# A change to a kernel

A Trainium2 kernel in raw Bass. Each change is traced through the code before it is run; then its result is given, and at the end why.

## The inputs

The reference program's inputs, by name, type and shape:

~~~text
L0_attn_hidden: float32 [4, 512, 256]
L0_attn_time_decay: float32 [256]
L0_attn_time_first: float32 [256]
L0_attn_time_mix_key: float32 [1, 1, 256]
L0_attn_time_mix_value: float32 [1, 1, 256]
L0_attn_time_mix_receptance: float32 [1, 1, 256]
L0_attn_Wk: float32 [256, 256]
L0_attn_Wv: float32 [256, 256]
L0_attn_Wr: float32 [256, 256]
L0_attn_Wo: float32 [256, 256]
L0_ffn_w_router: float32 [16, 256]
L0_ffn_w_gate: float32 [16, 256, 256]
L0_ffn_w_up: float32 [16, 256, 256]
L0_ffn_w_down: float32 [16, 256, 256]
~~~

## The kernel

This version passes the check below. Parts that the changes do not touch are left out, as marked.

~~~python
import concourse.bass as bass
from concourse import mybir
from contextlib import ExitStack
BATCH, SEQ, D = 4, 512, 256
E, TOPK = 16, 4
P = 128
C = D // P
TOK = BATCH * SEQ
T = TOK // P
TB = SEQ // P
ROWS = TOK * TOPK
UNIT = 2 * P
LEVELS = ROWS // (E * P)
# ... lines 14 to 21 stand in the diff
IDLE = LEVELS
IDLE_ROW = E * PLACE + LEVELS * P
ODD = 2 * E * PLACE
GROUPS = T // 2
# ... lines 26 to 32 stand in the diff
    ALU = mybir.AluOpType
# ... lines 34 to 45 stand in the diff
            return ctx.enter_context(nc.sbuf_tensor(name, shape, dt))
        def sem(name):
            return ctx.enter_context(nc.semaphore(name))
        wdn = sb("wdn", [P, C, E, D])
        wgu = sb("wgu", [P, E, C, 2 * D])
        kv = sb("kv", [P, 2, C, TOK])
        kT, vT = kv[:, 0], kv[:, 1]
        y4 = kv[:, :, :, :].rearrange("p a c n -> p (a c) n")
        rT = sb("rT", [P, C, TOK])
        woT = sb("woT", [P, C, D])
        ident = sb("ident", [P, P])
        vec = sb("vec", [P, 5 * C])
# ... lines 58 to 66 stand in the diff
        XG = 4
# ... lines 68 to 74 stand in the diff
            return arena[:, at[0] - n:at[0]]
        xnT = carve(XNT).rearrange("p (c b s) -> p c b s", c=C, b=BATCH)
# ... lines 77 to 86 stand in the diff
        num = carve(SEQ + 1)
        den = carve(SEQ + 1)
        args = carve(3 * SEQ).rearrange("p (a s) -> p a s", a=3)
# ... lines 90 to 105 stand in the diff
                n *= s
            v = scr_of[0][:, scr_at[0]:scr_at[0] + n]
            scr_at[0] += n
            assert scr_at[0] <= scr_end[0]
            if len(shape) == 1:
                return v
            names = "abc"[:len(shape)]
            return v.rearrange(f"p ({' '.join(names)}) -> p {' '.join(names)}", **dict(zip(names, shape)))
# ... lines 114 to 119 left out
        base = [scratch(E) for _ in range(BATCH + 1)]
# ... lines 121 to 126 left out
        before, ones = (scratch(P // 2).bitcast(f16) for _ in range(2))
        by_expert = scratch(2, E)
        spill_end, spill = (by_expert[:, n, :] for n in range(2))
# ... lines 130 to 136 stand in the diff
        sel = sel_flat.rearrange("p (t e) -> p t e", t=T)
        rsum, rinv, wsum, winv = (scratch(T) for _ in range(4))
# ... lines 139 to 145 left out
        ps = ctx.enter_context(nc.psum_tensor("ps", [P, 8, 512], f32))
        B_XT, B_G, B_HT, B_Y, B_R = 0, 1, 5, 6, 7
        XT_BANK = [B_XT, B_HT]
        LAST_Y_BANK = [(B_Y, B_XT), (B_HT, B_G)]
        XN_BANK = [(B_XT, B_Y), (B_HT, B_G + 3)]
        logits = ps[:, B_R, 0:T * E].rearrange("p (t e) -> p t e", t=T)
# ... lines 152 to 165 stand in the diff
        xn_ready = [sem(f"xn_ready{b}") for b in range(BATCH)]
        xnt_psum, xnt_ready = sem("xnt_psum"), sem("xnt_ready")
        zcol = sem("zcol")
        mix_ready = sem("mix_ready")
        decay_ready = sem("decay_ready")
        proj_psum, proj_out = sem("proj_psum"), sem("proj_out")
        logits_ready, z_ready, ez_ready = sem("logits_ready"), sem("z_ready"), sem("ez_ready")
        sel_ready, count_ready = sem("sel_ready"), sem("count_ready")
        place_ready, due_known = sem("place_ready"), sem("due_known")
        x_out = [sem(f"x_out{i}") for i in range(4)]
        tiles_out = sem("tiles_out")
        slots_known, weights_ready = sem("slots_known"), sem("weights_ready")
# ... lines 178 to 184 stand in the diff
        last_y_psum, last_y_ready = sem("last_y_psum"), sem("last_y_ready")
        args_ready, exps_ready = sem("args_ready"), sem("exps_ready")
# ... lines 187 to 193 stand in the diff
            sem("acc_ready"), sem("silu_ready"), sem("s_psum"), sem("s_ready"), sem("res_ready"))
        ffn_times_s = sem("ffn_times_s")
        AGAIN = range(GROUPS, 2 * GROUPS - 1)
        def finished(m):
            return m + (1 if m < GROUPS - 1 else 2)
        def uses(m):
            return 1 + m // RINGS
# ... lines 201 to 205 left out
        def tiles(i):
            if i < E // 2:
                return [(2 * i % (E // 2) + j, 2 * i // (E // 2)) for j in range(2)]
            if i < E:
                return [(i, j) for j in range(2)]
            return [(2 * i % E + j, 2 * i // E) for j in range(2)]
        def experts(i):
            return tuple(e for e, _ in tiles(i))
# ... lines 214 to 227 stand in the diff
            def level(k):
                if k < BLOCKS:
                    with eng.If(blocks > FIRST // 2 + k):
                        body(FIRST + 2 * k)
                        body(FIRST + 2 * k + 1)
                        level(k + 1)
            level(0)
# ... lines 235 to 267 left out
        def _(sp):
            for b in range(BATCH):
                sp.dma_start(x_sb[:, b * TB:(b + 1) * TB, :], x_v[:, b]).then_inc(x_in_s[b], 16)
            sp.dma_start(woT[:, :, :], woT_in.rearrange("(c p) n -> p c n", p=P)).then_inc(wo_in, 16)
            sp.dma_start(wdn[:, :, :, :].rearrange("p c e n -> p (c e n)"), wd_in).then_inc(wdn_in, 16)
            for k in range(2):
                ee = slice(k * LEVELS, (k + 1) * LEVELS)
# ... lines 275 to 310 stand in the diff
                sp.dma_start(out_v[:, tiles_of(m)], acc[:, q].rearrange("p (t n) -> p t n", t=2)).then_inc(out_stored[q], 16)
            sp.wait_ge(due_known, 1)
            for level in range(2):
                tiles_due = sp.value_load(due[0:1, level:level + 1], min_val=1, max_val=T)
                sp.wait_ge(tiles_out, tiles_due)
                if level == 0:
# ... lines 317 to 320 left out
                    sp.wait_ge(mix_ready, BATCH * 3)
                    load(2)
                    load(3)
# ... lines 324 to 369 stand in the diff
            for m in range(RINGS, GROUPS):
                sp.wait_ge(out_stored[m % RINGS], 16 * ring_uses(m))
# ... lines 372 to 377 stand in the diff
        @block.gpsimd
        def _(pool):
            done = [0]
            def link(ins):
                done[0] += 1
                ins.then_inc(pool_step, 1)
                pool.wait_ge(pool_step, done[0])
            link(pool.memset(ident[:, :], 0.0))
            pool.affine_select(out=ident[:, :], in_=ident[:, :], compare_op=ALU.not_equal, fill=1.0,
                               base=0, pattern=[[-1, P]], channel_multiplier=1).then_inc(consts, 1)
            pool.memset(mhalf, -0.5).then_inc(consts, 1)
            link(pool.memset(keep, 1.0))
            pool.memset(keep[:, :, 0:1], 0.0).then_inc(consts, 1)
            pool.memset(ones, 1.0).then_inc(consts, 1)
            pool.memset(ones16, 1.0).then_inc(consts, 1)
            link(pool.memset(before, 1.0))
            pool.affine_select(out=before, in_=before, compare_op=ALU.is_gt, fill=0.0,
                               base=0, pattern=[[1, P]], channel_multiplier=-1).then_inc(consts, 1)
# ... lines 396 to 402 stand in the diff
            for b in range(BATCH):
                t = slice(b * TB, (b + 1) * TB)
# ... lines 405 to 408 left out
            def tile_stored(t):
                pool.wait_ge(x_out[t % 4], 16 * TOPK * (t // 4 + 1))
                pool.sem_inc(tiles_out, 1)
# ... lines 412 to 463 stand in the diff
                act.dma_start(dst, src).then_inc(route_in, 16)
            for w, src in enumerate((wkT_in, wvT_in, wrT_in)):
                act.dma_start(wT[w], src.rearrange("(c p) n -> p c n", p=P)).then_inc(proj_in, 16)
            def load_experts(i):
                act.wait_ge(more_known, 1)
                act.wait_ge(up_psum, i - E // 2 + 1 if i < NEED + 4 else i - 3)
                for a in range(2):
                    n = 2 * (i - NEED) + a
                    expert = act.value_load(more_expert[0:1, n:n + 1], min_val=0, max_val=E - 1)
                    act.dma_start(wgu[:, more_spaces(i)[a]].rearrange("p c n -> p (c n)"),
                                  wgu_in[bass.ds(expert, 1)].rearrange("a p n -> p (a n)")).then_inc(more_loaded[i % 4], 16)
# ... lines 475 to 510 left out
            for b in range(BATCH):
                for w in range(3):
                    for c in range(C):
# ... lines 514 to 519 left out
                        else:
                            nc.scalar.copy(dst, src).then_inc(proj_out, 1)
# ... lines 522 to 526 left out
            def evac_x(i):
                act.wait_ge(xt_psum, i + 1)
                wait(act, up_psum, i - 1)
                nc.scalar.copy(xTg[:, i % 2].rearrange("p c t -> p (c t)"), ps[:, XT_BANK[i % 2], :]).then_inc(xt_ready, 1)
            def silu(i, par):
# ... lines 532 to 541 stand in the diff
            def silu_acc(m):
                act.wait_ge(acc_ready, finished(m))
                nc.scalar.activation(acc[:, m % RINGS, :], acc[:, m % RINGS, :], ACT.Silu).then_inc(silu_ready, 1)
            def begin(i):
# ... lines 546 to 557 left out
                if i == 2:
# ... lines 559 to 571 stand in the diff
                end(units - 1)
# ... lines 573 to 579 stand in the diff
            def optional_from(units):
                if units == NP:
                    drain(units)
                    return
                if units == FIRST:
                    with act.If(blocks > units // 2):
                        two_more(units)
                    with act.Else():
                        drain(units)
                else:
                    with act.If(blocks <= units // 2):
                        drain(units)
                    with act.Else():
                        two_more(units)
            def two_more(units):
                end(units - 1)
                begin(units)
                end(units)
                begin(units + 1)
                optional_from(units + 2)
            for i in range(FIRST):
# ... lines 601 to 607 stand in the diff
                    end(i)
            optional_from(FIRST)
# ... lines 610 to 615 left out
            for j in range(2):
                act.wait_ge(acc_ready, GROUPS + j)
# ... lines 618 to 623 left out
        def _(pe):
# ... lines 625 to 686 left out
            def between1(n):
                if n == 1:
# ... lines 689 to 695 stand in the diff
            project(2)
            count_ended()
            project(3)
            def transpose_x(i):
                pe.wait_ge(xg_in[i % XG], 32 * (i // XG + 1))
                wait(pe, xt_ready, i - 1)
# ... lines 702 to 706 left out
            def gate_up(i, par, spaces):
                pe.wait_ge(xt_ready, i + 1)
                pieces = [(spaces[0], 0, UNIT)] if spaces[0] == spaces[1] else [(e, a * P, P) for a, e in enumerate(spaces)]
                for half, free, done in ((0, sg_ready, gate_psum), (1, h_ready, up_psum)):
                    wait(pe, free, i - 1)
                    for e, first, n in pieces:
                        for h in range(C):
                            at_n = half * D + h * P
# ... lines 715 to 772 left out
            def drain(units):
                end(units - 1)
                gate_up_more(units - 1)
                for n in range(2):
                    down_last(n, units - 2 + n, n, down_weights(units - 2 + n))
                for n in range(LATE_S, GROUPS):
                    project_out(n, LATE_S_BANK[n - LATE_S])
            def optional_from(units):
                if units == NP:
                    drain(units)
                    return
                if units == FIRST:
                    with pe.If(blocks > units // 2):
                        two_more(units)
                    with pe.Else():
                        drain(units)
                else:
                    with pe.If(blocks <= units // 2):
                        drain(units)
                    with pe.Else():
                        two_more(units)
            def two_more(units):
                end(units - 1)
                begin(units)
                end(units)
                begin(units + 1)
                optional_from(units + 2)
            for i in range(FIRST):
                if i == 1:
                    pe.wait_ge(proj_out, BATCH * 3 * C)
# ... lines 803 to 809 stand in the diff
            optional_from(FIRST)
        @block.vector
        def _(dve):
            V = nc.vector
            done = [0]
            def link(ins):
                done[0] += 1
                ins.then_inc(dve_step, 1)
                dve.wait_ge(dve_step, done[0])
            def inner(a, n=E):
                return a.unsqueeze(2).to_broadcast([a.shape[0], a.shape[1], n])
# ... lines 821 to 868 left out
            flat = lambda a: a.rearrange("p a b -> p (a b)")
# ... lines 870 to 872 left out
            def choose(b):
                tt = slice(b * TB, (b + 1) * TB)
# ... lines 875 to 888 left out
                V.tensor_tensor(sel[:, tt], gt[:, tt], eq[:, tt], ALU.add).then_inc(sel_ready, 1)
            dve.wait_ge(consts, N_CONSTS)
            dve.wait_ge(decay_ready, 1)
            V.tensor_scalar(decay[:, :], decay[:, :], -1.0, None, ALU.mult)
            over = lambda a, n=TB: a.unsqueeze(1).to_broadcast([P, n, E])
            def places_of(b):
                tt = slice(b * TB, (b + 1) * TB)
# ... lines 896 to 905 stand in the diff
                for level in range(2):
                    ins = V.tensor_tensor(below[0:1, level], pos[0:1].rearrange("p t e -> p e t"),
# ... lines 908 to 927 left out
            dve.wait_ge(sel_ready, BATCH)
            V.tensor_tensor(z, lg, inner(m8[:, :, 0]), ALU.subtract).then_inc(z_ready, 1)
# ... lines 930 to 934 left out
            by_slot = lambda a: a.unsqueeze(2).to_broadcast([P, T, TOPK, E])
            def row_weights():
# ... lines 937 to 944 stand in the diff
                link(V.tensor_tensor(wsel, prob, sel, ALU.mult))
                link(V.tensor_reduce(wsum, wsel, X, ALU.add))
                link(V.reciprocal(winv, wsum))
                link(V.tensor_tensor(coef, wsel, inner(winv), ALU.mult))
# ... lines 949 to 954 stand in the diff
                link(V.tensor_scalar(ntr, ntilei, ODD - P, None, ALU.bitwise_and))
                link(V.tensor_scalar(spill, ntr, float(-LEVELS * P), 0.0, ALU.add, ALU.max))
# ... lines 957 to 960 left out
                V.tensor_scalar(ended[:, 1], ended[:, 0], of_expert[:, 1:2], None, ALU.mult).then_inc(ended_ready, 1)
            def due_in_time():
# ... lines 963 to 965 left out
                link(V.tensor_reduce(late_f, most, X, ALU.max))
# ... lines 967 to 985 stand in the diff
                link(V.tensor_scalar(c, c, 1, None, ALU.logical_shift_right))
# ... lines 987 to 992 stand in the diff
            mixed(2, 2)
# ... lines 994 to 998 left out
            def hidden(i, par):
                dve.wait_ge(sg_ready, i + 1)
                dve.wait_ge(up_psum, i + 1)
# ... lines 1002 to 1007 stand in the diff
                k, v, r = kT[:, c, cols], vT[:, c, cols], rT[:, c, cols]
                w, first = decay[:, c:c + 1], vec[:, C + c:C + c + 1]
# ... lines 1010 to 1040 left out
                elif part == "end":
                    link(V.tensor_tensor(ta, ta, tb, ALU.mult))
# ... lines 1043 to 1051 stand in the diff
                        t = 2 * g + j
                        a, y = acc[:, q, j * D:(j + 1) * D], y4[:, k, (2 * q + j) * D:(2 * q + j + 1) * D]
# ... lines 1054 to 1059 left out
                ins.then_inc(acc_ready, 1)
            def gated(m):
                q, g = m % RINGS, m % GROUPS
                dve.wait_ge(silu_ready, finished(m))
# ... lines 1064 to 1066 left out
                dve.wait_ge(xre_in[q], 16 * uses(m))
                V.tensor_tensor(acc[:, q], acc[:, q], xre[:, q], ALU.add).then_inc(res_ready, 1)
            more_tiles()
# ... lines 1070 to 1076 stand in the diff
                for m in GATED_AT.get(i, ()):
                    gated(m)
# ... lines 1079 to 1089 stand in the diff
            gated(5)
            gated(6)
            last = GROUPS - 1
            q = last % RINGS
            dve.wait_ge(out_stored[q], 16 * ring_uses(last - RINGS))
            def last_tile(j, slots=range(TOPK)):
# ... lines 1096 to 1102 stand in the diff
                    else:
                        ins = V.scalar_tensor_tensor(out=a, in0=y, scalar=coef4[:, t, k:k + 1], in1=a, op0=ALU.mult, op1=ALU.add)
                    if k < TOPK - 1:
                        link(ins)
                    else:
                        ins.then_inc(acc_ready, 1)
            def last_gated(j):
                dve.wait_ge(silu_ready, last + j + 1)
                dve.wait_ge(s_ready, GROUPS)
                a = acc[:, q, j * D:(j + 1) * D]
                link(V.tensor_tensor(a, a, rT[:, j, 2 * last * P:2 * (last + 1) * P], ALU.mult))
# ... lines 1114 to 1122 stand in the diff
                    summed(m)
                    gated(m)
# ... lines 1125 to 1147 left out
~~~

## The check

Each version is built for the chip and then run in the instruction-level simulator with its race detector on. The run must end, and the outputs must be finite and agree with the reference within bounds. A version can fail by a data race, a semaphore race, a deadlock, NaN or inf, wrong values, a read of memory that it has not written, or a refusal by the build. The simulator fills memory that was never written with NaN and refuses most reads of bytes that still belong to an earlier tile. The race detector takes semaphore waits and drains, with what follows from them, as order. Queue order serves between TensorE's matmuls and transposes, except in the row-tile case below; on another engine it does not order a compute instruction's write after an earlier compute instruction's read, whatever the distance. It also counts as data races, when nothing orders them, two engines on one PSUM bank and 32-partition quadrant, reads included; two matmuls from different row tiles of one tiling mode into one bank and quadrant; and two Pool instructions in which different Q7 cores both read or both write the same 16 partitions, the cores being counted from each operand's start partition. A wait on an engine's compute instruction covers its earlier compute instructions. Most reads of SBUF or PSUM bytes last written under another tensor's name are refused, padding included.

## Change 1, to the kernel above

~~~diff
--- before.py
+++ after.py
@@ -14,8 +14,10 @@
 NEED = LEVELS * E // 2
 MORE = 3 * 16
 FIRST = NEED + 2
-LAG = 6
-LEAVING = 2 * (NEED + LAG - FIRST)
+ROW = D + E
+SLOTS = 6
+WIDE = 3 * SLOTS
+JUNK = 1 + ROWS
 NP = NEED + MORE // 2
 BLOCKS = (NP - FIRST) // 2
 PLACE = TOK + P
@@ -26,7 +28,7 @@
 LN_EPS = 1e-5
 NEG_INF = -1e38
 AHEAD_MAX = 34.5
-assert LEVELS == 4 and NEED == 32 and C == 2 and NP % 2 == 0
+assert LEVELS == 4 and NEED == 32 and C == 2 and NP % 2 == 0 and WIDE < FIRST - 2
 def rwkv_times_moe(nc, x_in, vec_in, wkT_in, wvT_in, wrT_in, woT_in, wrouT_in, wgu_in, wd_in, out):
     f32, i32 = mybir.dt.float32, mybir.dt.int32
     f16 = mybir.dt.float16
@@ -34,12 +36,12 @@
     ACT = mybir.ActivationFunctionType
     X = mybir.AxisListType.X
     places = IDLE_ROW + IDLE * P
-    x_rows = nc.dram_tensor("x_rows", [places, D], f32, kind="Internal").ap()
-    y_rows = nc.dram_tensor("y_rows", [places, D], f32, kind="Internal").ap()
+    x_rows = nc.dram_tensor("x_rows", [places, ROW], f32, kind="Internal").ap()
+    y_tok = nc.dram_tensor("y_tok", [JUNK + (LEVELS * E + 4) * P, D], f32, kind="Internal").ap()
     x_v = x_in.rearrange("b (t p) d -> p b t d", p=P)
     out_order = lambda a: a.rearrange("b (t p) d -> p (b t) d", p=P)
     out_v = out_order(out)
-    y_bits = y_rows.bitcast(i32)
+    y_groups = y_tok.bitcast(i32)[1:JUNK].rearrange("(p t s) d -> p t s d", t=T, s=TOPK)
     ctx = ExitStack()
     with ctx:
         def sb(name, shape, dt=f32):
@@ -58,9 +60,13 @@
         decay = sb("decay", [P, C])
         place = sb("place", [P, T, TOPK], i32)
         row_end = sb("row_end", [1, E], i32)
-        zeros = sb("zeros", [P, D])
+        zeros = sb("zeros", [P, ROW])
         more_expert = sb("more_expert", [1, MORE], i32)
-        more_row = sb("more_row", [1, LEAVING + MORE], i32)
+        more_row = sb("more_row", [1, MORE], i32)
+        more_of = sb("more_of", [P, MORE])
+        beyond = sb("beyond", [P, LEVELS, E])
+        junk_more = sb("junk_more", [P, 2, 2])
+        by_e = sb("by_e", [P, E])
         due = sb("due", [1, 2], i32)
         used = sb("used", [1, 12], i32)
         coef4 = sb("coef4", [P, T, TOPK])
@@ -68,7 +74,7 @@
         XNT = C * BATCH * (SEQ + 1)
         MIXN = C * SEQ
         RINGS = 4
-        arena = sb("arena", [P, XNT + 6 * MIXN + 3 * C * D + 2 * D])
+        arena = sb("arena", [P, XNT + 6 * MIXN + 3 * C * D + 2 * D + 607])
         at = [0]
         def carve(n):
             at[0] += n
@@ -77,10 +83,16 @@
         mix = [[carve(MIXN).rearrange("p (c s) -> p c s", c=C) for _ in range(3)] for _ in range(2)]
         wT = [carve(C * D).rearrange("p (c n) -> p c n", c=C) for _ in range(3)]
         at[0] = 0
-        xg_own = carve(2 * 2 * D).rearrange("p (b j n) -> p b j n", b=2, j=2)
+        unit_rows = lambda: carve(2 * ROW).rearrange("p (j n) -> p j n", j=2)
+        xg_first = unit_rows()
         xTg = carve(2 * C * UNIT).rearrange("p (b c t) -> p b c t", b=2, c=C)
+        send_at = carve(2 * NP).bitcast(i32).rearrange("p (u j) -> p u j", j=2)
+        picked = carve(2 * E).rearrange("p (j e) -> p j e", j=2)
+        sent, unsent = carve(2), carve(2)
+        at[0] = XNT // 2
+        xg = [xg_first] + [unit_rows() for _ in range(XG - 1)]
+        assert at[0] <= XNT
         sg = carve(2 * C * UNIT).rearrange("p (b n) -> p b n", b=2)
-        xg_mid = carve(2 * 2 * D).rearrange("p (b j n) -> p b j n", b=2, j=2)
         hT = carve(2 * C * UNIT).rearrange("p (b h t) -> p b h t", b=2, h=C)
         ysb = carve(2 * 2 * D).rearrange("p (b j n) -> p b j n", b=2, j=2)
         mrun = carve(SEQ + 1)
@@ -90,16 +102,19 @@
         ta = carve(SEQ)
         tb = carve(SEQ)
         xre = carve(RINGS * 2 * D).rearrange("p (q n) -> p q n", q=RINGS)
-        xg = [xg_own[:, 0], xg_own[:, 1], xg_mid[:, 0], xg_mid[:, 1]]
-        assert len(xg) == XG
         wrou = sb("wrou", [P, C, E])
-        x_sb = wgu[:, E - LEVELS:E].rearrange("p e c n -> p (e c n)").rearrange("p (t n) -> p t n", n=D)
+        not_first = wgu[:, E // 2:].rearrange("p e c n -> p (e c n)")
+        x_at = E // 2 * C * 2 * D - T * ROW
+        x_row = not_first[:, x_at:].rearrange("p (t n) -> p t n", n=ROW)
+        x_sb, to_rows = x_row[:, :, 0:D], x_row[:, :, D:ROW].bitcast(i32)
         LATE = RINGS * 2 * D
         late = sb("late", [P, LATE])
         acc = late[:, :].rearrange("p (q n) -> p q n", q=RINGS)
         lgT = vT[0:E, 1, :].rearrange("e (b s) -> e b s", b=BATCH)
-        scr_of = [wgu[:, E - 2 * LEVELS:E - LEVELS].rearrange("p e c n -> p (e c n)")]
-        scr_at, scr_end = [0], [T * D]
+        y_at = [ysb[:, 0], ysb[:, 1]] + [acc[:, q].rearrange("p (j n) -> p j n", j=2) for q in range(RINGS)]
+        assert len(y_at) == SLOTS
+        scr_of = [not_first]
+        scr_at, scr_end = [0], [x_at]
         def scratch(*shape):
             n = 1
             for s in shape:
@@ -130,7 +145,7 @@
         on_diag, of_expert = scratch(2, E)[0:E], scratch(2)[0:E]
         ended = scratch(2 * MORE // 2).bitcast(f16)[0:E, :].rearrange("e (q n) -> e q n", q=2)
         iota_more, row_base, skipped = (scratch(MORE) for _ in range(3))
-        leaving_rows = scratch(LEAVING)
+        row_at, rows_upto, junk = scratch(T), scratch(LEVELS, E), scratch(LEVELS, E)
         scr_of[0], scr_at[0], scr_end[0] = late, 0, LATE
         prob, slot, keep, z = (scratch(T, E) for _ in range(4))
         sel_flat = scratch(T * E // 2).bitcast(f16)
@@ -152,14 +167,14 @@
         LG_BANK = [B_G, B_G + 1, B_XT, B_Y]
         COUNT_BANK = [B_HT, B_XT, B_Y, B_HT]
         prefix = [ps[:, COUNT_BANK[b], 0:(TB + 1) * E].rearrange("p (t e) -> p t e", t=TB + 1) for b in range(BATCH)]
-        more_ps = ps[0:1, B_R, 0:2 * MORE].rearrange("p (q n) -> p q n", q=2)
+        more_ps = ps[:, B_R, 0:2 * MORE].rearrange("p (q n) -> p q n", q=2)
         x_in_s = [sem(f"x_in{b}") for b in range(BATCH)]
         route_in, proj_in, wo_in = sem("route_in"), sem("proj_in"), sem("wo_in")
         wgu_in_s, wdn_in = [sem(f"wgu_in{i}") for i in range(2 + E // 2)], sem("wdn_in")
         more_loaded = [sem(f"more_loaded{i}") for i in range(4)]
         zeros_ready, zeros_stored, ends_known = sem("zeros_ready"), sem("zeros_stored"), sem("ends_known")
         consts = sem("consts")
-        N_CONSTS = 13
+        N_CONSTS = 17
         var_ready, rstd_ready, nbias_ready = sem("var_ready"), sem("rstd_ready"), sem("nbias_ready")
         lg_psum, lg_ready, lg_copied = sem("lg_psum"), sem("lg_ready"), sem("lg_copied")
         unmix_ready, shift_ready = sem("unmix_ready"), sem("shift_ready")
@@ -178,7 +193,8 @@
         ended_ready, more_psum, more_known = sem("ended_ready"), sem("more_psum"), sem("more_known")
         pool_turn = sem("pool_turn")
         xg_in = [sem(f"xg_in{i}") for i in range(XG)]
-        y_out = [sem(f"y_out{i}") for i in range(2)]
+        send_known = sem("send_known")
+        y_out = [sem(f"y_out{i}") for i in range(SLOTS)]
         xt_psum, xt_ready = sem("xt_psum"), sem("xt_ready")
         gate_psum, up_psum, sg_ready, h_ready = sem("gate_psum"), sem("up_psum"), sem("sg_ready"), sem("h_ready")
         y_psum, y_ready = sem("y_psum"), sem("y_ready")
@@ -187,7 +203,7 @@
         wkv_ready = sem("wkv_ready")
         dve_step, pool_step = sem("dve_step"), sem("pool_step")
         y_in = [sem(f"y_in{i}") for i in range(RINGS)]
-        y_last_in = [sem(f"y_last_in{i}") for i in range(2 * TOPK)]
+        y_last_in = [sem(f"y_last_in{i}") for i in range(4)]
         xre_in = [sem(f"xre_in{i}") for i in range(RINGS)]
         out_stored = [sem(f"out_stored{i}") for i in range(RINGS)]
         acc_ready, silu_ready, s_psum, s_ready, res_ready = (
@@ -214,14 +230,17 @@
         def rows(i, j):
             e, level = tiles(i)[j]
             return e * PLACE + level * P
+        def slot_of(i):
+            return i % SLOTS if i < WIDE else i % 2
+        def sent_before(i, slot):
+            return 32 * sum(slot_of(n) == slot for n in range(i))
         def more_spaces(i):
             return 2 * (i % 4), 2 * (i % 4) + 1
         def wait(eng, s, value):
             if not isinstance(value, int) or value > 0:
                 eng.wait_ge(s, value)
         def units_used(eng):
-            return (eng.value_load(used[0:1, 0:1], min_val=FIRST // 2, max_val=NP // 2),
-                    eng.value_load(used[0:1, 1:2], min_val=FIRST - LAG, max_val=NP - LAG))
+            return eng.value_load(used[0:1, 0:1], min_val=FIRST // 2, max_val=NP // 2)
         def again(eng):
             return eng.value_load(used[0:1, 5:6], min_val=0, max_val=1)
         def optional(eng, blocks, body):
@@ -275,36 +294,43 @@
                 sp.dma_start(wgu[:, ee].rearrange("p e c n -> p e (c n)"),
                              wgu_in[ee].rearrange("e p n -> p e n")).then_inc(wgu_in_s[k], 16)
             sp.wait_ge(zeros_ready, 1)
-            sp.dma_start(x_rows[IDLE_ROW:].rearrange("(p t) d -> p t d", p=P), zeros[:, :].unsqueeze(1).to_broadcast([P, IDLE, D])
+            sp.dma_start(x_rows[IDLE_ROW:].rearrange("(p t) d -> p t d", p=P), zeros[:, :].unsqueeze(1).to_broadcast([P, IDLE, ROW])
                          ).then_inc(zeros_stored, 16)
             sp.wait_ge(ends_known, 1)
             for e in range(E):
                 end = sp.value_load(row_end[0:1, e:e + 1], min_val=0, max_val=E * PLACE - P)
                 sp.dma_start(x_rows[bass.ds(end, P), :], zeros[:, :]).then_inc(zeros_stored, 16)
+            def rows_free(i):
+                wait(sp, xt_psum, i - XG + 1)
+                wait(sp, send_known, i - XG + 1)
             def load(i):
-                wait(sp, xt_psum, i - XG + 1)
+                rows_free(i)
                 for j in range(2):
                     sp.dma_start(xg[i % XG][:, j, :], x_rows[rows(i, j):rows(i, j) + P, :]).then_inc(xg_in[i % XG], 16)
-            def store_y(i):
-                sp.wait_ge(y_ready, i + 1)
+            def load_more(i):
+                rows_free(i)
                 for j in range(2):
-                    sp.dma_start(y_rows[rows(i, j):rows(i, j) + P, :], ysb[:, i % 2, j, :]).then_inc(y_out[i % 2], 16)
-            def tile_row(n):
-                return sp.value_load(more_row[0:1, n], min_val=LEVELS * P, max_val=places - P)
-            def load_more(i):
-                wait(sp, xt_psum, i - XG + 1)
-                for j in range(2):
-                    n = LEAVING + 2 * (i - NEED) + j
-                    row = tile_row(slice(n, n + 1))
+                    n = 2 * (i - NEED) + j
+                    row = sp.value_load(more_row[0:1, n:n + 1], min_val=LEVELS * P, max_val=places - P)
                     sp.dma_start(xg[i % XG][:, j, :], x_rows[bass.ds(row, P), :]).then_inc(xg_in[i % XG], 16)
-            def store_more(ready, value, par, j, row):
-                sp.wait_ge(ready, value)
-                sp.dma_start(y_rows[bass.ds(row, P), :], ysb[:, par, j, :]).then_inc(y_out[par], 16)
             def load_x(m):
                 q = m % RINGS
                 if m >= RINGS:
                     sp.wait_ge(res_ready, finished(m - RINGS))
                 sp.dma_start(xre[:, q].rearrange("p (t n) -> p t n", t=2), out_order(x_in)[:, tiles_of(m)]).then_inc(xre_in[q], 16)
+            def rows_ready(units):
+                for n in range(SLOTS):
+                    sp.wait_ge(y_out[n], sent_before(units, n))
+            def y_ring(q):
+                return y4[:, :, 2 * q * D:2 * (q + 1) * D].bitcast(i32).rearrange("p s (t d) -> p t s d", t=2)
+            def load_y(m):
+                q = m % RINGS
+                if m < RINGS:
+                    sp.wait_ge(wkv_ready, C * (q + 1))
+                else:
+                    sp.wait_ge(acc_ready, finished(m - RINGS))
+                for j in range(2):
+                    sp.dma_start(y_ring(q)[:, j], y_groups[:, 2 * (m % GROUPS) + j]).then_inc(y_in[q], 16)
             def store(m):
                 q = m % RINGS
                 sp.wait_ge(res_ready, finished(m))
@@ -324,46 +350,42 @@
                     sp.wait_ge(slots_known, 1)
                     sp.wait_ge(more_known, 1)
                     once_more = again(sp)
-                    first = sp.value_load(used[0:1, 6:7], min_val=0, max_val=2 * (NP - FIRST))
+                    all_sent = sp.value_load(used[0:1, 3:4], min_val=32 * (FIRST - WIDE) // 2, max_val=32 * NP // 2)
+            Y_AT = {24: 0, 25: 1, 26: 2, 29: 3, 30: 4}
             for i in range(XG, NEED):
                 if i == E:
                     sp.wait_ge(tiles_out, T)
                 load(i)
-                if i >= LAG:
-                    store_y(i - LAG)
                 if i == E // 2:
                     sp.wait_ge(proj_out, BATCH * 3 * C)
                     for m in range(RINGS):
                         load_x(m)
+                if i in Y_AT:
+                    rows_ready(E if Y_AT[i] < 3 else E * 3 // 2)
+                    load_y(Y_AT[i])
             load_more(NEED)
-            store_y(NEED - LAG)
             store(0)
             load_x(RINGS)
             load_more(NEED + 1)
-            store_y(NEED - LAG + 1)
-            def step(i):
-                load_more(i)
-                for j in range(2):
-                    n = 2 * (i - FIRST) + j
-                    store_more(y_ready, i - LAG + 1, i % 2, j, tile_row(slice(n, n + 1)))
-            blocks, low = units_used(sp)
-            optional(sp, blocks, step)
-            last_rows = [tile_row(bass.ds(first + n, 1)) for n in range(2 * LAG - 4, 2 * LAG)]
-            for n in range(LAG):
-                par = (FIRST - LAG + n) % 2
-                for j in range(2):
-                    row = tile_row(bass.ds(first + (2 * n + j), 1)) if n < LAG - 2 else last_rows[2 * (n - LAG + 2) + j]
-                    if n < LAG - 2:
-                        store_more(y_ready, low + n + 1, par, j, row)
-                    else:
-                        store_more(last_y_ready, 2 * (n - LAG + 2) + j + 1, par, j, row)
-                if 0 < n <= 3:
-                    store(n)
-                    load_x(n + RINGS)
+            blocks = units_used(sp)
+            optional(sp, blocks, load_more)
+            for m in range(1, 4):
+                store(m)
+                load_x(m + RINGS)
+            rows_ready(NEED)
+            load_y(5)
+            load_y(6)
+            last = GROUPS - 1
+            q = last % RINGS
+            sp.wait_ge(acc_ready, finished(last - RINGS))
+            for par in range(2):
+                sp.wait_ge(y_out[par], all_sent)
+            for j in range(2):
+                for n in range(2):
+                    k = slice(2 * n, 2 * n + 2)
+                    sp.dma_start(y_ring(q)[:, j, k], y_groups[:, 2 * last + j, k]).then_inc(y_last_in[2 * j + n], 16)
             for m in range(4, 7):
                 store(m)
-            last = GROUPS - 1
-            q = last % RINGS
             for j in range(2):
                 sp.wait_ge(res_ready, last + j + 1)
                 sp.dma_start(out_v[:, 2 * last + j, :], acc[:, q, j * D:(j + 1) * D]).then_inc(out_stored[q], 16)
@@ -372,6 +394,7 @@
             with sp.If(once_more > 0):
                 for m in AGAIN:
                     load_x(m)
+                    load_y(m)
                     store(m)
                 for m in AGAIN[-RINGS:]:
                     sp.wait_ge(out_stored[m % RINGS], 16 * ring_uses(m))
@@ -396,7 +419,9 @@
             for dst, pattern, first, chan in ((iota_more, [[P, MORE]], 0, 0), (row_base, [[P, MORE]], LEVELS * P, 1),
                                               (srow, [[1, TOPK]], 1, 0), (most_due, [[P, 3]], 2 * P, 0),
                                               (base[0], [[PLACE, E]], 1, 0), (limits, [[P, 2], [PLACE, E]], P + 1, 0),
-                                              (leaving_rows, [[PLACE, LEAVING]], (E - LEAVING) * PLACE + (LEVELS - 1) * P, 0)):
+                                              (row_at, [[TOPK, T]], 0, T * TOPK), (rows_upto, [[P, LEVELS], [PLACE, E]], 1, 1),
+                                              (junk, [[P, LEVELS * E]], JUNK, 1),
+                                              (junk_more[:, :], [[P, 4]], JUNK + LEVELS * E * P, 1), (by_e[:, :], [[1, E]], 0, 0)):
                 pool.iota(dst, pattern, base=first, channel_multiplier=chan,
                           allow_small_or_imprecise_dtypes=True).then_inc(consts, 1)
             pool.wait_ge(consts, N_CONSTS)
@@ -412,52 +437,53 @@
             for t in range(T):
                 pool.wait_ge(place_ready, t // TB + 1)
                 for s in range(TOPK):
-                    pool.indirect_dma_start(out=x_rows, in_=x_sb[:, t, :], in_offset=None,
+                    pool.indirect_dma_start(out=x_rows, in_=x_row[:, t, :], in_offset=None,
                                             out_offset=bass.IndirectOffsetOnAxis(ap=place[:, t, s:s + 1], axis=0),
                                             bounds_check=last_row, oob_is_err=False).then_inc(x_out[t % 4], 16)
                     if s == TOPK // 2 - 1 and t > 1:
                         tile_stored(t - 2)
             tile_stored(T - 2)
             tile_stored(T - 1)
-            def rows_ready(units):
-                for par in range(2):
-                    pool.wait_ge(y_out[par], units)
-            def load_slot(q, j, t, k, done):
-                at_n = (2 * q + j) * D
-                pool.indirect_dma_start(out=y4[:, k, at_n:at_n + D].bitcast(i32), out_offset=None, in_=y_bits,
-                                        in_offset=bass.IndirectOffsetOnAxis(ap=place[:, t, TOPK - 1 - k:TOPK - k], axis=0)
-                                        ).then_inc(done, 16)
-            def load_rows(m):
-                q = m % RINGS
-                if m < RINGS:
-                    pool.wait_ge(wkv_ready, C * (q + 1))
+            last_y_row = pool.to_reg(JUNK + (LEVELS * E + 4) * P - 1)
+            def send_tile(i, j):
+                pool.indirect_dma_start(out=y_tok, in_=y_at[slot_of(i)][:, j, :], in_offset=None,
+                                        out_offset=bass.IndirectOffsetOnAxis(ap=send_at[:, i, j:j + 1], axis=0),
+                                        bounds_check=last_y_row, oob_is_err=False).then_inc(y_out[slot_of(i)], 16)
+            def send(i):
+                pool.wait_ge(send_known, i + 1)
+                pool.wait_ge(y_ready, i + 1)
+                for j in range(2):
+                    send_tile(i, j)
+            def drain(units):
+                pool.wait_ge(send_known, units)
+                for n in range(2):
+                    for j in range(2):
+                        pool.wait_ge(last_y_ready, 2 * n + j + 1)
+                        send_tile(units - 2 + n, j)
+            def optional_from(units):
+                if units == NP:
+                    drain(units)
+                    return
+                if units == FIRST:
+                    with pool.If(blocks > units // 2):
+                        two_more(units)
+                    with pool.Else():
+                        drain(units)
                 else:
-                    pool.wait_ge(acc_ready, finished(m - RINGS))
-                for j in range(2):
-                    for k in range(TOPK):
-                        load_slot(q, j, 2 * (m % GROUPS) + j, k, y_in[q])
-            rows_ready(32 * (E // 2))
-            for m in range(3):
-                load_rows(m)
-            rows_ready(32 * (E * 3 // 4))
-            load_rows(3)
-            load_rows(4)
-            pool.wait_ge(slots_known, 1)
-            scattered = pool.value_load(used[0:1, 3:4], min_val=32 * (FIRST // 2), max_val=32 * (NP // 2))
-            once_more = again(pool)
-            rows_ready(32 * (NEED // 2))
-            load_rows(5)
-            load_rows(6)
-            last = GROUPS - 1
-            pool.wait_ge(acc_ready, finished(last - RINGS))
-            for par in range(2):
-                pool.wait_ge(y_out[par], scattered)
-            for j in range(2):
-                for k in range(TOPK):
-                    load_slot(last % RINGS, j, 2 * last + j, k, y_last_in[TOPK * j + k])
-            with pool.If(once_more > 0):
-                for m in AGAIN:
-                    load_rows(m)
+                    with pool.If(blocks <= units // 2):
+                        drain(units)
+                    with pool.Else():
+                        two_more(units)
+            def two_more(units):
+                send(units - 2)
+                send(units - 1)
+                optional_from(units + 2)
+            for i in range(FIRST - 2):
+                send(i)
+                if i == E:
+                    pool.wait_ge(slots_known, 1)
+                    blocks = units_used(pool)
+            optional_from(FIRST)
         @block.scalar
         def _(act):
             for dst, src in ((vec[:, :], vec_in), (wrou[:, :, :], wrouT_in.rearrange("(c p) n -> p c n", p=P))):
@@ -532,10 +558,12 @@
                 act.wait_ge(gate_psum, i + 1)
                 wait(act, h_ready, i - 1)
                 nc.scalar.activation(sg[:, par], ps[:, B_G + 2 * par, :], ACT.Silu).then_inc(sg_ready, 1)
-            def evac_y(i, par, scattered):
+            def evac_y(i):
                 act.wait_ge(y_psum, i + 1)
-                wait(act, y_out[par], scattered)
-                nc.scalar.copy(ysb[:, par].rearrange("p j n -> p (j n)"), ps[:, B_Y, :]).then_inc(y_ready, 1)
+                if i == 2:
+                    act.wait_ge(weights_ready, 1)
+                wait(act, y_out[slot_of(i)], sent_before(i, slot_of(i)))
+                nc.scalar.copy(y_at[slot_of(i)].rearrange("p j n -> p (j n)"), ps[:, B_Y, :]).then_inc(y_ready, 1)
             def evac_s(n, bank=B_R):
                 act.wait_ge(s_psum, n + 1)
                 nc.scalar.copy(rT[:, :, 2 * n * P:2 * (n + 1) * P], ps[:, bank, :].rearrange("p (c s) -> p c s", c=C)).then_inc(s_ready, 1)
@@ -559,13 +587,15 @@
                     act.wait_ge(more_known, 1)
                 if i == E // 2:
                     act.wait_ge(tiles_out, T)
+                if i == 1 + LEVELS:
+                    act.wait_ge(tiles_out, 1)
                 if 2 <= i < 2 + LEVELS:
                     load_expert(E // 2 + i - 2)
                 elif E // 2 <= i < E // 2 + LEVELS:
                     load_expert(i + LEVELS)
             def end(i):
                 if i > 1:
-                    evac_y(i - 2, i % 2, 32 * ((i - 2) // 2))
+                    evac_y(i - 2)
                 if i in S_AT:
                     evac_s(S_AT[i])
             def drain(units):
@@ -573,7 +603,7 @@
                 silu(units - 1, (units - 1) % 2)
                 for n in range(2):
                     par = n % 2
-                    act.wait_ge(y_out[par], 32 * (units // 2 - 1))
+                    act.wait_ge(y_out[par], sent_before(units - 2, par))
                     for j in range(2):
                         act.wait_ge(last_y_psum, 2 * n + j + 1)
                         nc.scalar.copy(ysb[:, par, j, :], ps[:, LAST_Y_BANK[n][j], j * D:(j + 1) * D]).then_inc(last_y_ready, 1)
@@ -601,7 +631,7 @@
                 begin(i)
                 if i == NEED - 2:
                     act.wait_ge(slots_known, 1)
-                    blocks, _ = units_used(act)
+                    blocks = units_used(act)
                     once_more = again(act)
                     loads = [act.value_load(used[0:1, n:n + 1], min_val=32, max_val=32 * (NP - NEED) // 4) for n in (11, 7)]
                 if i < FIRST - 1:
@@ -689,7 +719,7 @@
                     count_rows(3)
             def count_ended():
                 pe.wait_ge(ended_ready, 1)
-                nc.tensor.matmul(more_ps, ones[0:E, 0:1], ended, start=True, stop=True).then_inc(more_psum, 1)
+                nc.tensor.matmul(more_ps, ones[0:E, :], ended, start=True, stop=True).then_inc(more_psum, 1)
             count_rows(0)
             project(0, between0)
             project(1, between1)
@@ -803,7 +833,7 @@
                 if i == NEED - 2:
                     pe.wait_ge(more_known, 1)
                     pe.wait_ge(slots_known, 1)
-                    blocks, _ = units_used(pe)
+                    blocks = units_used(pe)
                 begin(i)
                 if i < FIRST - 1:
                     end(i)
@@ -896,10 +926,12 @@
                 dve.wait_ge(count_ready, b + 1)
                 V.tensor_tensor(pos[:, tt], prefix[b][:, 0:TB, :], over(base[b]), ALU.add)
                 link(V.tensor_tensor(base[b + 1], prefix[b][:, TB, :], base[b], ALU.add))
+                V.tensor_tensor_scan(flat(slot[:, tt]), flat(keep[:, tt]), flat(sel[:, tt]), 0.0, ALU.mult, ALU.add)
                 link(V.tensor_tensor(chosen_pos[:, tt], pos[:, tt], sel[:, tt], ALU.mult))
                 for t in range(b * TB, (b + 1) * TB):
                     ins = V.max(k8[:, t, :], chosen_pos[:, t, :])
                 link(ins)
+                V.tensor_tensor(to_rows[:, tt], slot[:, tt], inner(row_at[:, tt]), ALU.add)
                 V.tensor_scalar(place[:, tt, :], k8[:, tt, 0:TOPK], -1.0, None, ALU.add).then_inc(place_ready, 1)
             def levels_due():
                 V.tensor_scalar(row_end[:, :], base[BATCH][0:1], -1.0, None, ALU.add).then_inc(ends_known, 1)
@@ -937,8 +969,7 @@
                 dve.wait_ge(ez_ready, 1)
                 dve.wait_ge(proj_psum, (BATCH - 1) * 3 * C)
                 V.tensor_reduce(rsum, prob, X, ALU.add)
-                link(V.tensor_tensor_scan(flat(slot), flat(keep), flat(sel), 0.0, ALU.mult, ALU.add))
-                V.tensor_tensor(slot, slot, sel, ALU.mult)
+                link(V.tensor_tensor(slot, slot, sel, ALU.mult))
                 link(V.reciprocal(rinv, rsum))
                 V.tensor_tensor(eq4, by_slot(slot), srow.unsqueeze(1).unsqueeze(3).to_broadcast([P, T, TOPK, E]), ALU.is_equal)
                 link(V.tensor_tensor(prob, prob, inner(rinv), ALU.mult))
@@ -949,6 +980,9 @@
                 late4 = late_prod.rearrange("p t (s e) -> p t s e", s=TOPK)
                 link(V.tensor_tensor(late4, eq4, by_slot(coef), ALU.mult))
                 V.tensor_reduce(coef4[:, :, :], late4, X, ALU.add).then_inc(weights_ready, 1)
+            def rows_beyond():
+                link(V.tensor_tensor(beyond[:, :, :], rows_upto, over(base[BATCH], LEVELS), ALU.is_ge))
+                V.tensor_tensor(beyond[:, :, :], beyond[:, :, :], junk, ALU.mult)
             def ended_before():
                 link(V.tensor_tensor(totals, base[BATCH], base[0], ALU.subtract))
                 link(V.tensor_scalar(ntilei, totals, float(P - 1), None, ALU.add))
@@ -967,19 +1001,18 @@
                 V.tensor_copy(used[:, 5:6], late_f)
             def more_tiles():
                 dve.wait_ge(more_psum, 1)
-                V.tensor_scalar(more_expert[:, :], more_ps[:, 0, :], float(E - 1), None, ALU.min)
-                V.tensor_copy(more_row[:, 0:LEAVING], leaving_rows[0:1])
-                link(V.tensor_tensor(skipped[0:1], row_base[0:1], more_ps[:, 1, :], ALU.subtract))
-                V.scalar_tensor_tensor(out=more_row[:, LEAVING:], in0=more_ps[:, 0, :], scalar=float(PLACE), in1=skipped[0:1],
+                V.tensor_copy(more_of[:, :], more_ps[:, 0, :])
+                V.tensor_scalar(more_expert[:, :], more_ps[0:1, 0, :], float(E - 1), None, ALU.min)
+                link(V.tensor_tensor(skipped[0:1], row_base[0:1], more_ps[0:1, 1, :], ALU.subtract))
+                V.scalar_tensor_tensor(out=more_row[:, :], in0=more_ps[0:1, 0, :], scalar=float(PLACE), in1=skipped[0:1],
                                        op0=ALU.mult, op1=ALU.add).then_inc(more_known, 1)
             def slots_done():
                 half, a, b, c = used[:, 0:1], used[:, 9:10], used[:, 10:11], endi
                 link(V.tensor_scalar(endf, spill_end[0:1, E - 1:E], 1.0 / P, float(2 * NEED + 3), ALU.mult, ALU.add))
                 link(V.tensor_scalar(endi, endf, float(2 * FIRST), None, ALU.max))
                 link(V.tensor_scalar(half, endi, 2, None, ALU.logical_shift_right))
-                V.tensor_scalar(used[:, 1:2], half, 2, -LAG, ALU.mult, ALU.add)
-                V.tensor_scalar(used[:, 3:4], half, 32, None, ALU.mult)
-                V.tensor_scalar(used[:, 6:7], half, 4, -2 * FIRST, ALU.mult, ALU.add)
+                V.tensor_scalar(used[:, 1:2], half, 2, -4, ALU.mult, ALU.add)
+                V.tensor_scalar(used[:, 3:4], half, 32, 32 * (WIDE // SLOTS - WIDE // 2), ALU.mult, ALU.add)
                 link(V.tensor_scalar(a, half, -(NEED // 2 - 1), None, ALU.add))
                 link(V.tensor_scalar(b, a, 1, None, ALU.logical_shift_right))
                 link(V.tensor_scalar(c, half, -(NEED // 2 - 2), None, ALU.add))
@@ -987,6 +1020,7 @@
                 V.tensor_scalar(used[:, 11:12], c, (NP - NEED) // 4, 32, ALU.min, ALU.mult)
                 V.tensor_scalar(used[:, 7:8], b, 32, None, ALU.mult).then_inc(slots_known, 1)
             mixed(2, 0)
+            rows_beyond()
             ended_before()
             mixed(2, 1)
             due_in_time()
@@ -1002,6 +1036,25 @@
                 wait(dve, y_psum, i - 1)
                 V.tensor_tensor(hT[:, par].rearrange("p h t -> p (h t)"), sg[:, par], ps[:, B_G + 2 * par + 1, :],
                                 ALU.mult).then_inc(h_ready, 1)
+            def send_rows(i):
+                dve.wait_ge(xg_in[i % XG], 32 * (i // XG + 1))
+                marks = xg[i % XG].bitcast(i32)
+                if i < NEED:
+                    (e, level), (e1, level1) = tiles(i)
+                    flat_marks = marks.rearrange("p j n -> p (j n)")
+                    last = beyond[:, level, e:e + 2] if level == level1 else beyond[:, 0:2, e]
+                    V.tensor_tensor(send_at[:, i, :], flat_marks[:, D + e:ROW + D + e1 + 1:ROW + e1 - e], last,
+                                    ALU.max).then_inc(send_known, 1)
+                    return
+                for j in range(2):
+                    n = 2 * (i - NEED) + j
+                    ins = V.scalar_tensor_tensor(out=picked[:, j], in0=by_e[:, :], scalar=more_of[:, n:n + 1], in1=marks[:, j, D:ROW],
+                                                 op0=ALU.is_equal, op1=ALU.mult)
+                link(ins)
+                link(V.tensor_reduce(sent, picked, X, ALU.add))
+                link(V.scalar_tensor_tensor(out=unsent, in0=sent, scalar=0.0, in1=junk_more[:, i % 2],
+                                            op0=ALU.is_equal, op1=ALU.mult))
+                V.tensor_tensor(send_at[:, i, :], sent, unsent, ALU.add).then_inc(send_known, 1)
             def wkv(o, c, part):
                 piece = o * C + c
                 cols = slice(o * SEQ, (o + 1) * SEQ)
@@ -1043,9 +1096,11 @@
                     V.tensor_tensor(r, ta, r, ALU.mult).then_inc(wkv_ready, 1)
             def summed(m):
                 q = m % RINGS
-                dve.wait_ge(y_in[q], 2 * TOPK * 16 * (uses(m) - (m >= GROUPS and q == RINGS - 1)))
+                dve.wait_ge(y_in[q], 2 * 16 * (uses(m) - (m >= GROUPS and q == RINGS - 1)))
                 if m >= RINGS:
                     dve.wait_ge(out_stored[q], 16 * ring_uses(m - RINGS))
+                else:
+                    dve.wait_ge(y_out[2 + q], sent_before(WIDE, 2 + q))
                 g = m % GROUPS
                 for k in range(TOPK):
                     for j in range(2):
@@ -1070,7 +1125,10 @@
             dve.wait_ge(proj_out, BATCH * 3 * C)
             for part in ARGS:
                 wkv(0, 0, part)
+            send_rows(0)
+            send_rows(1)
             for i in range(FIRST - 2):
+                send_rows(i + 2)
                 hidden(i, i % 2)
                 for piece, part in WKV_AT.get(i, ()):
                     wkv(piece // C, piece % C, part)
@@ -1079,11 +1137,15 @@
                 for m in SUMMED_AT.get(i, ()):
                     summed(m)
             dve.wait_ge(slots_known, 1)
-            blocks, low = units_used(dve)
+            blocks = units_used(dve)
+            low = dve.value_load(used[0:1, 1:2], min_val=FIRST - 4, max_val=NP - 4)
             once_more = again(dve)
-            optional(dve, blocks, lambda i: hidden(i - 2, i % 2))
-            hidden(low + LAG - 2, FIRST % 2)
-            hidden(low + LAG - 1, (FIRST - 1) % 2)
+            def next_unit(i):
+                send_rows(i)
+                hidden(i - 2, i % 2)
+            optional(dve, blocks, next_unit)
+            hidden(low + 2, FIRST % 2)
+            hidden(low + 3, (FIRST - 1) % 2)
             summed(5)
             gated(4)
             summed(6)
@@ -1096,7 +1158,8 @@
                 t = 2 * last + j
                 a = acc[:, q, j * D:(j + 1) * D]
                 for k in slots:
-                    dve.wait_ge(y_last_in[TOPK * j + k], 16)
+                    if k % 2 == 0:
+                        dve.wait_ge(y_last_in[2 * j + k // 2], 16)
                     y = y4[:, k, (2 * q + j) * D:(2 * q + j + 1) * D]
                     if k == 0:
                         ins = V.tensor_scalar(a, y, coef4[:, t, 0:1], None, ALU.mult)
@@ -1114,9 +1177,9 @@
                 dve.wait_ge(xre_in[q], 16 * uses(last))
                 V.tensor_tensor(a, a, xre[:, q, j * D:(j + 1) * D], ALU.add).then_inc(res_ready, 1)
             last_tile(0)
-            last_tile(1, range(TOPK - 1))
+            last_tile(1, range(2))
             last_gated(0)
-            last_tile(1, range(TOPK - 1, TOPK))
+            last_tile(1, range(2, TOPK))
             last_gated(1)
             with dve.If(once_more > 0):
                 for m in AGAIN:
~~~

### Trace

1. Hunks in order.
 - Constants: ROW=272, SLOTS=6, WIDE=18, JUNK=8193; LAG and LEAVING go.
 - DRAM: x_rows rows widen to 272; y_rows becomes y_tok, with view y_groups.
 - SBUF: zeros widened; more_of, beyond, junk_more, by_e added; arena +607; carves moved; x_row with to_rows inside wgu; y_at = two ysb plus four acc slots.
 - Scratch: row_at, rows_upto, junk. more_ps on all partitions. N_CONSTS 17.
 - Semaphores: send_known, six y_out, four y_last_in.
 - SP: y stores go, load_y comes. Pool: gathers go, scatters `send` come.
 - ACT: evac_y slots, new waits. PE: count_ended M=128. DVE: slot scan, to_rows, rows_beyond, send_rows, used fields, waits.

2. Space. Bytes per partition: wdn 32768, wgu 65536, kv 32768, rT 16384, woT 2048, ident 512, vec 40, decay 8, place 256, row_end 64, zeros 1088, three more_* 576, beyond 256, junk_more 16, by_e 64, due 8, used 48, coef4 256, arena 12903*4=51612, wrou 128, late 8192. The sum is 212628. The Trainium skill (SBUF) leaves about 208 KiB, 212992. Rounding each small tensor up to 32 bytes adds 108, giving 212736, which fits. Carves: xg_first 544, xTg to 1568, send_at 1680, picked, sent and unsent 1716; from 2052, three units reach 3684 (<=4104); sg 4708, hT 5732, ysb 6756, mrun/num/den 8295, args 9831, ta/tb 10855, xre 12903. That is exactly the arena.

3. Do the moved carves hit live data? xnT is (c b s), 513 columns per b. xg[0] at 0..544 and xg[1] at 2052..2596 touch only b=0 and 1; the old pair at 0..1024 also touched b=0 and 1. The wait before load(0) is among left-out lines, but the same mixes are needed. xg[2], xg[3] follow `sp.wait_ge(mix_ready, BATCH * 3)`. sg, hT and ysb over mix are first written after gate_psum or later, behind project(3) on PE. send_at and picked follow `dve.wait_ge(proj_out, BATCH * 3 * C)`. Likely closed.

4. x_row starts at 8192-4352=3840 in not_first, so expert 11 (3072..4096) overlaps tile 0 (3840..4112). load_expert(11) runs at i=5; `if i == 1 + LEVELS: act.wait_ge(tiles_out, 1)` precedes it, and tiles_out 1 follows all four scatters of tile 0. Experts 12 and up follow tiles_out T. Experts 8 to 10 cover scratch only, behind more_known. The scratch total against 3840 cannot be formed, since several scratch lines are left out.

5. Row marks. slot is the running count of sel over experts; keep column 0 resets it. row_at=64p+4t, so to_rows=1+64p+4t+s, matching `[1:JUNK]` as "(p t s) d". The scan is completed by the chosen_pos link before to_rows reads it. place_ready's instruction comes after to_rows, so Pool's wait covers it. Slot order is ascending by expert, as srow and coef4 take it; the old reversed place index is gone with the gathers.

6. Junk rows. rows_upto=1+p+128l+2176e against base[4]=1+2176e+count gives beyond exactly for r>=count. junk ends at JUNK+64*128-1 and junk_more at JUNK+68*128-1, equal to last_y_row. The iotas number +5-1, and 13+4=17. iota writes junk [P,4,16] with a one-dimension pattern of 64: element counts agree; whether the builder compares dimensions is not shown.

7. send_rows for i=0: tiles (0,0),(1,0), indices 256 and 529, step 273=ROW+1. i=8: expert 8, levels 0 and 1, indices 264 and 536, step 272, with `beyond[:, 0:2, e]`. i=31: experts 14, 15, level 3. All right. Zero rows have mark 0, so max gives junk. For more units, by_e==more_of picks the mark; an idle tile gives 0 and junk_more. Is `sent` rewritten while the last add reads it? The next unit's `link(ins)` waits on a later DVE instruction before the reduce, which covers the add.

8. Do two scatters write one junk_more row unordered? Units 32 and 34 share it. evac_y(34), or drain, waits y_out[0] for unit 32, and send(34) waits for that evacuation. Ordered.

9. Slots. Units 0..17 use i%6, then i%2. evac_y(6) waits y_out[0]>=32; evac_y(18) waits 96. rows_ready(16) asks 96 of slots 0..3 and 64 of slots 4 and 5. Could unit 16 stand in for unit 10 in slot 4? evac_y(16) already waited 64, so no mixing. The acc slots first hold scratch: unit 2's evacuation waits weights_ready, and y(2) itself needs hidden(2), after DVE's set-up. summed(0) waits y_out[2]>=96, i.e. units 2, 8, 14 sent, before writing acc[0]. Closed.

10. Totals. Slot 0 gets 3+(units-18)/2 = half-6 units; used[3]=32*half-192. half=17 gives 352, above min_val 256. low=2*half-4, and hidden(low+2), hidden(low+3) are the last two units. Pool: sends 0..31, then drain(34) sends 32, 33; two_more(34) sends 32, 33 and goes on. Branches match ACT and PE.

11. load_y. Groups 0..2 need positions below 256, which units 0..15 hold; the late check and `once_more` stand as before. y_in gets 32 per load; m=11 waits 32*(3-1)=64 with loads m=3 and 11. y_ring writes kv columns of batch q after wkv_ready 2(q+1), or after acc_ready. Last tiles: four DMAs, waits at k=0 and 2 on index 2j+k//2. Bitcast sides agree, so no HWDGE cast.

12. Deadlock. SP now blocks on y inside the load loop. At i=24 it needs y of units up to 15, and unit 25 is not needed for those. At i=29 it needs wkv_ready 8 while DVE can finish i=27. At i=30 it needs acc_ready 1 with DVE able to finish i=28. store(0) needs gated(0) with DVE able to finish i=29. WKV_AT, SUMMED_AT and GATED_AT are left out, so this cannot be closed; nothing printed contradicts it. rows_free waits send_known i-3, set two loop trips ahead of hidden; no cycle there.

13. PSUM. more_ps now covers four quadrants of B_R. ended_ready on DVE covers earlier logits reads, and partition 0 was overwritten already before. DVE reads it in more_tiles before any wkv, hence before any project_out into B_R. `ones[0:E, :]` is M=128 at K=16, legal.

14. Weighing. No certain fault was met. The riskiest new access is ACT's evacuation into acc slots shared with scratch and summed, closed by weights_ready and `dve.wait_ge(y_out[2 + q], sent_before(WIDE, 2 + q))`. What remains is SP blocking against unseen schedules, the unseen scratch total and the iota shapes. The forecast is a pass.

Verdict before the run: it passes the check (chance of passing: 75 in 100).

### Result

The version deadlocked.

~~~text
DeadlockException: Deadlock detected!
simulate(): machine quiescent with 15 timeline(s) still parked — deadlock:
  Core 0: DVE waits for an instruction of its own.
  The program has branches, so an instruction said to be still to come may never run.
  Core 0: DVE is stuck at I-9298 (TensorScalarPtr, kernel.py:1112): dve_step (Sem187
~~~

## Trying a fix

The message, cut inside its `dve_step` entry, has DVE waiting on its own `dve_step` at kernel.py:1112. By the diff's numbering that line is in left-out code of `summed`, likely the call after `optional`. `link` raises `done[0]` while the kernel is built. The change made `next_unit` call `send_rows(i)`, whose branch for `i >= NEED` holds three `link` calls, inside the `eng.If` of `optional`. Each skipped unit withholds three increments, up to 66 over 22 units, yet later waits count them. The old body, `hidden`, printed no `link`. One repair is a count that no code after the branches reads. The levels nest, so a separate semaphore stays exact inside them, and `dve_step` counts only unskipped work. The other printed `optional` bodies hold no link.

~~~diff
--- before.py
+++ after.py
@@ -203,4 +203,5 @@
         wkv_ready = sem("wkv_ready")
         dve_step, pool_step = sem("dve_step"), sem("pool_step")
+        pick_step = sem("pick_step")
         y_in = [sem(f"y_in{i}") for i in range(RINGS)]
         y_last_in = [sem(f"y_last_in{i}") for i in range(4)]
@@ -1037,4 +1038,9 @@
                 V.tensor_tensor(hT[:, par].rearrange("p h t -> p (h t)"), sg[:, par], ps[:, B_G + 2 * par + 1, :],
                                 ALU.mult).then_inc(h_ready, 1)
+            picks = [0]
+            def link_pick(ins):
+                picks[0] += 1
+                ins.then_inc(pick_step, 1)
+                dve.wait_ge(pick_step, picks[0])
             def send_rows(i):
                 dve.wait_ge(xg_in[i % XG], 32 * (i // XG + 1))
@@ -1051,7 +1057,7 @@
                     ins = V.scalar_tensor_tensor(out=picked[:, j], in0=by_e[:, :], scalar=more_of[:, n:n + 1], in1=marks[:, j, D:ROW],
                                                  op0=ALU.is_equal, op1=ALU.mult)
-                link(ins)
-                link(V.tensor_reduce(sent, picked, X, ALU.add))
-                link(V.scalar_tensor_tensor(out=unsent, in0=sent, scalar=0.0, in1=junk_more[:, i % 2],
+                link_pick(ins)
+                link_pick(V.tensor_reduce(sent, picked, X, ALU.add))
+                link_pick(V.scalar_tensor_tensor(out=unsent, in0=sent, scalar=0.0, in1=junk_more[:, i % 2],
                                             op0=ALU.is_equal, op1=ALU.mult))
                 V.tensor_tensor(send_at[:, i, :], sent, unsent, ALU.add).then_inc(send_known, 1)
~~~

Units 32 and 33 always run and bring `pick_step` to 6; each nested unit adds 3 and is reached only after all earlier ones. After the branches only `dve_step` is read, with nothing skipped. The same instructions are still waited for, so `picked`, `sent` and `unsent` stay ordered. One more semaphore is needed. The last tile and rerun of the groups lie behind the old stop, so a hidden fault there is the main risk. Chance of passing: 83 in 100.

The patched version passed the check.

The run confirms that the build-time count in the optional units was the fault and that its removal uncovers no other in the simulator; the patched version was not run on a chip. The patch cures it, keeps the same waits and gives up nothing but one semaphore. That the stuck call followed `optional` was said as likely, from left-out lines. "`dve_step` counts only unskipped work" is too wide: `with dve.If(once_more > 0)` calls `summed` and `gated`, which likely link too, from left-out lines; it is the last branch in the printed part of the DVE block.

## Why change 1 failed

The rule comes from the code's own arithmetic: a wait's value fixed while the program is built must not exceed the increments that can arrive on any path reaching it, and where the wait is to order an instruction, it must not be reachable without that instruction's own increment or another that covers it, such as a later compute instruction's of the same engine. Before the change the optional body was `hidden` alone, which has no `link`, so count and semaphore agreed whichever blocks ran. A chip would hang too: the Trainium skill's page on hangs lists unsatisfiable semaphore waits as a cause.

The trace in hindsight. Step 7 missed the fault. Its ordering argument, "The next unit's `link(ins)` waits on a later DVE instruction", is sound, but it took `link` as a plain wait and never followed `done[0]`. Step 12 examined deadlock only between engines, over y, wkv, acc, gated and send_known, and left out an engine waiting on itself. Its "nothing printed contradicts it" is false, since the printed `link` and `optional` do. Step 10 compared the branches on Pool, ACT and PE and passed over the DVE branch.

The printed code was enough to find it. At half=17, the value that step 10 itself used, no optional block runs and the shortfall is at its largest, 66.

Step 14's "No certain fault was met" is therefore false for every run that skips a block. The passing run of the patched version bears out the orderings and counts of steps 8 to 10 for the simulated input.

To carry over. When a change puts a helper that counts semaphore steps at build time inside a run-time branch, compute the count on the skipped path and compare it with the waits on that semaphore after the branch.
